# Routing of the last two batches moved one step later in the shared-expert phase, with the Vector engine's placement and block table moved behind the down accumulation

A Trainium2 kernel in raw Bass, reviewed for correctness before it was run.

## The reference

~~~python
import numpy as np
import jax
import jax.numpy as jnp
def _softmax(x, axis=-1):
    return jax.nn.softmax(x, axis=axis)
def _gelu(x):
    return jax.nn.gelu(x, approximate=True)
def _silu(x):
    return jax.nn.silu(x)
def _sigmoid(x):
    return jax.nn.sigmoid(x)
def _layernorm(x, axis=-1, eps=1e-05):
    m = jnp.mean(x, axis=axis, keepdims=True)
    v = jnp.var(x, axis=axis, keepdims=True)
    return (x - m) / jnp.sqrt(v + eps)
def _scatter_add(tgt, idx, src, axis=0):
    return tgt.at[idx].add(src)
def _segment_sum(src, seg, n):
    return jax.ops.segment_sum(src, seg, n)
kernel_name = 'mk_flamingo_gated_d1_seqx_r4_957b65'
def setup_inputs(seed: int=0):
    np.random.seed(seed)
    _w = jnp.asarray
    def _rec_inputs():
        import jax
        import jax.numpy as jnp
        _rk = jax.random.key(seed)
        x = -0.000125 + 0.9999 * jax.random.normal(jax.random.fold_in(_rk, 1), (4, 512, 512), jnp.float32)
        _lenS = 512 - jax.random.randint(jax.random.fold_in(_rk, 7), (4,), 0, max(1, 512 // 4) + 1, jnp.int32)
        _lenS2 = 1601 - jax.random.randint(jax.random.fold_in(_rk, 8), (4,), 0, max(1, 1601 // 4) + 1, jnp.int32)
        _ctx_2048P = jax.random.normal(jax.random.fold_in(_rk, 11), (4, 16, 512), jnp.float32)
        _ctx_2048c = jax.random.dirichlet(jax.random.fold_in(_rk, 511), 0.3 * jnp.ones((16,), jnp.float32), (4, 1601))
        _ctx_2048t = jnp.einsum('bsk,bkd->bsd', _ctx_2048c, _ctx_2048P)
        _ctx_2048t = _ctx_2048t * jax.lax.rsqrt(jnp.mean(jnp.square(_ctx_2048t)) + 1e-12) * 0.953939
        ctx_2048 = 1.72703e-05 + 1.00003 * (_ctx_2048t + 0.3 * jax.random.normal(jax.random.fold_in(_rk, 611), (4, 1601, 512), jnp.float32))
        _g = jax.random.normal(jax.random.fold_in(_rk, 9001), (2, 1), jnp.float32)
        _g = jnp.sign(_g) * jnp.maximum(jnp.abs(_g), 1.0) + (_g == 0) * 1.0
        g_xattn = _g[0]
        g_ffn = _g[1]
        return (x, ctx_2048, g_xattn, g_ffn)
    x, ctx_2048, g_xattn, g_ffn = _rec_inputs()
    def _L0_xattn_setup():
        import jax, jax.numpy as jnp
        import numpy as np
        DIM = 512
        NH = 16
        HD = DIM // NH
        EPS = 1e-06
        IMG_LEN = 257
        def rms_norm(x, w, eps=EPS):
            xf = x.astype(jnp.float32)
            y = xf * jax.lax.rsqrt(jnp.mean(xf * xf, axis=-1, keepdims=True) + eps)
            return y.astype(x.dtype) * w
        def linear(x, w, b):
            return jnp.einsum('blc,oc->blo', x, w) + b
        def attention(q, k, v):
            scale = 1.0 / jnp.sqrt(jnp.asarray(HD, q.dtype))
            scores = jnp.einsum('bqhd,bkhd->bhqk', q, k) * scale
            probs = jax.nn.softmax(scores, axis=-1)
            return jnp.einsum('bhqk,bkhd->bqhd', probs, v)
        key = jax.random.key(seed)
        ks = jax.random.split(key, 12)
        B, L = (2, 2048)
        s = 0.02
        inp = {'x': jax.random.normal(ks[0], (B, L, DIM), jnp.float32), 'context': jax.random.normal(ks[1], (B, 769, DIM), jnp.float32), 'q_w': jax.random.normal(ks[2], (DIM, DIM), jnp.float32) * s, 'q_b': jnp.zeros((DIM,), jnp.float32), 'k_w': jax.random.normal(ks[3], (DIM, DIM), jnp.float32) * s, 'k_b': jnp.zeros((DIM,), jnp.float32), 'v_w': jax.random.normal(ks[4], (DIM, DIM), jnp.float32) * s, 'v_b': jnp.zeros((DIM,), jnp.float32), 'k_img_w': jax.random.normal(ks[5], (DIM, DIM), jnp.float32) * s, 'k_img_b': jnp.zeros((DIM,), jnp.float32), 'v_img_w': jax.random.normal(ks[6], (DIM, DIM), jnp.float32) * s, 'v_img_b': jnp.zeros((DIM,), jnp.float32), 'o_w': jax.random.normal(ks[7], (DIM, DIM), jnp.float32) * s, 'o_b': jnp.zeros((DIM,), jnp.float32), 'norm_q_w': jnp.ones((DIM,), jnp.float32), 'norm_k_w': jnp.ones((DIM,), jnp.float32), 'norm_k_img_w': jnp.ones((DIM,), jnp.float32)}
        return inp
    _L0_xattn_all = _L0_xattn_setup()
    _L0_xattn_in = {k: v for k, v in _L0_xattn_all.items() if k in ('q_w', 'q_b', 'k_w', 'k_b', 'v_w', 'v_b', 'k_img_w', 'k_img_b', 'v_img_w', 'v_img_b', 'o_w', 'o_b', 'norm_q_w', 'norm_k_w', 'norm_k_img_w')}
    del _L0_xattn_all
    def _L0_ffn_setup():
        import jax, jax.numpy as jnp
        import numpy as np
        H = 512
        E = 8
        TOPK = 2
        I_MOE = 256
        I_SH = 1024
        def _silu_and_mul(gu):
            g, u = jnp.split(gu, 2, axis=-1)
            return jax.nn.silu(g) * u
        key = jax.random.key(seed)
        ks = jax.random.split(key, 6)
        s = lambda *sh: 1.0 / np.sqrt(sh[-2])
        hidden_states = jax.random.normal(ks[0], (2, 256, H), dtype=jnp.float32)
        w_gate = jax.random.normal(ks[1], (H, E), dtype=jnp.float32) * (1.0 / np.sqrt(H))
        w_gate_up = jax.random.normal(ks[2], (E, H, 2 * I_MOE), dtype=jnp.float32) * (1.0 / np.sqrt(H))
        w_down = jax.random.normal(ks[3], (E, I_MOE, H), dtype=jnp.float32) * (1.0 / np.sqrt(I_MOE))
        w_sh_gate_up = jax.random.normal(ks[4], (H, 2 * I_SH), dtype=jnp.float32) * (1.0 / np.sqrt(H))
        w_sh_down = jax.random.normal(ks[5], (I_SH, H), dtype=jnp.float32) * (1.0 / np.sqrt(I_SH))
        return {'hidden_states': hidden_states, 'w_gate': w_gate, 'w_gate_up': w_gate_up, 'w_down': w_down, 'w_sh_gate_up': w_sh_gate_up, 'w_sh_down': w_sh_down}
    _L0_ffn_all = _L0_ffn_setup()
    _L0_ffn_in = {k: v for k, v in _L0_ffn_all.items() if k in ('w_gate', 'w_gate_up', 'w_down', 'w_sh_gate_up', 'w_sh_down')}
    del _L0_ffn_all
    return {'x': x, 'ctx_2048': ctx_2048, 'g_xattn': g_xattn, 'g_ffn': g_ffn, 'L0_xattn_q_w': _L0_xattn_in['q_w'], 'L0_xattn_q_b': _L0_xattn_in['q_b'], 'L0_xattn_k_w': _L0_xattn_in['k_w'], 'L0_xattn_k_b': _L0_xattn_in['k_b'], 'L0_xattn_v_w': _L0_xattn_in['v_w'], 'L0_xattn_v_b': _L0_xattn_in['v_b'], 'L0_xattn_k_img_w': _L0_xattn_in['k_img_w'], 'L0_xattn_k_img_b': _L0_xattn_in['k_img_b'], 'L0_xattn_v_img_w': _L0_xattn_in['v_img_w'], 'L0_xattn_v_img_b': _L0_xattn_in['v_img_b'], 'L0_xattn_o_w': _L0_xattn_in['o_w'], 'L0_xattn_o_b': _L0_xattn_in['o_b'], 'L0_xattn_norm_q_w': _L0_xattn_in['norm_q_w'], 'L0_xattn_norm_k_w': _L0_xattn_in['norm_k_w'], 'L0_xattn_norm_k_img_w': _L0_xattn_in['norm_k_img_w'], 'L0_ffn_w_gate': _L0_ffn_in['w_gate'], 'L0_ffn_w_gate_up': _L0_ffn_in['w_gate_up'], 'L0_ffn_w_down': _L0_ffn_in['w_down'], 'L0_ffn_w_sh_gate_up': _L0_ffn_in['w_sh_gate_up'], 'L0_ffn_w_sh_down': _L0_ffn_in['w_sh_down']}
def reference(x, ctx_2048, g_xattn, g_ffn, L0_xattn_q_w, L0_xattn_q_b, L0_xattn_k_w, L0_xattn_k_b, L0_xattn_v_w, L0_xattn_v_b, L0_xattn_k_img_w, L0_xattn_k_img_b, L0_xattn_v_img_w, L0_xattn_v_img_b, L0_xattn_o_w, L0_xattn_o_b, L0_xattn_norm_q_w, L0_xattn_norm_k_w, L0_xattn_norm_k_img_w, L0_ffn_w_gate, L0_ffn_w_gate_up, L0_ffn_w_down, L0_ffn_w_sh_gate_up, L0_ffn_w_sh_down):
    import jax
    import jax.numpy as jnp
    def _L0_xattn_ref(x, context, q_w, q_b, k_w, k_b, v_w, v_b, k_img_w, k_img_b, v_img_w, v_img_b, o_w, o_b, norm_q_w, norm_k_w, norm_k_img_w):
        import jax, jax.numpy as jnp
        import numpy as np
        DIM = 512
        NH = 16
        HD = DIM // NH
        EPS = 1e-06
        IMG_LEN = 257
        def rms_norm(x, w, eps=EPS):
            xf = x.astype(jnp.float32)
            y = xf * jax.lax.rsqrt(jnp.mean(xf * xf, axis=-1, keepdims=True) + eps)
            return y.astype(x.dtype) * w
        def linear(x, w, b):
            return jnp.einsum('blc,oc->blo', x, w) + b
        def attention(q, k, v):
            scale = 1.0 / jnp.sqrt(jnp.asarray(HD, q.dtype))
            scores = jnp.einsum('bqhd,bkhd->bhqk', q, k) * scale
            probs = jax.nn.softmax(scores, axis=-1)
            return jnp.einsum('bhqk,bkhd->bqhd', probs, v)
        B, L, _ = x.shape
        ctx_img = context[:, :IMG_LEN]
        ctx_txt = context[:, IMG_LEN:]
        q = rms_norm(linear(x, q_w, q_b), norm_q_w).reshape(B, L, NH, HD)
        k = rms_norm(linear(ctx_txt, k_w, k_b), norm_k_w).reshape(B, -1, NH, HD)
        v = linear(ctx_txt, v_w, v_b).reshape(B, -1, NH, HD)
        k_img = rms_norm(linear(ctx_img, k_img_w, k_img_b), norm_k_img_w).reshape(B, -1, NH, HD)
        v_img = linear(ctx_img, v_img_w, v_img_b).reshape(B, -1, NH, HD)
        img_x = attention(q, k_img, v_img)
        txt_x = attention(q, k, v)
        out = (txt_x + img_x).reshape(B, L, DIM)
        return linear(out, o_w, o_b)
    def _L0_ffn_ref(hidden_states, w_gate, w_gate_up, w_down, w_sh_gate_up, w_sh_down):
        import jax, jax.numpy as jnp
        import numpy as np
        H = 512
        E = 8
        TOPK = 2
        I_MOE = 256
        I_SH = 1024
        def _silu_and_mul(gu):
            g, u = jnp.split(gu, 2, axis=-1)
            return jax.nn.silu(g) * u
        orig_shape = hidden_states.shape
        x = hidden_states.reshape(-1, orig_shape[-1])
        router_logits = x @ w_gate
        probs = jax.nn.softmax(router_logits, axis=-1)
        topk_w, topk_ids = jax.lax.top_k(probs, TOPK)
        topk_w = topk_w / jnp.sum(topk_w, axis=-1, keepdims=True)
        combine = jnp.sum(topk_w[..., None] * jax.nn.one_hot(topk_ids, E, dtype=x.dtype), axis=1)
        gu = jnp.einsum('th,ehf->etf', x, w_gate_up)
        act = _silu_and_mul(gu)
        eo = jnp.einsum('eti,eih->eth', act, w_down)
        routed = jnp.einsum('te,eth->th', combine, eo)
        shared = _silu_and_mul(x @ w_sh_gate_up) @ w_sh_down
        return (routed + shared).reshape(orig_shape)
    x = x + jnp.tanh(g_xattn[0]) * _L0_xattn_ref(_layernorm(x, axis=-1), ctx_2048, L0_xattn_q_w, L0_xattn_q_b, L0_xattn_k_w, L0_xattn_k_b, L0_xattn_v_w, L0_xattn_v_b, L0_xattn_k_img_w, L0_xattn_k_img_b, L0_xattn_v_img_w, L0_xattn_v_img_b, L0_xattn_o_w, L0_xattn_o_b, L0_xattn_norm_q_w, L0_xattn_norm_k_w, L0_xattn_norm_k_img_w)
    x = x + jnp.tanh(g_ffn[0]) * _L0_ffn_ref(_layernorm(x, axis=-1), L0_ffn_w_gate, L0_ffn_w_gate_up, L0_ffn_w_down, L0_ffn_w_sh_gate_up, L0_ffn_w_sh_down)
    return x
_drawn_inputs = setup_inputs
def setup_inputs(seed=0):
    import zlib
    import numpy as np
    out = dict(_drawn_inputs(seed))
    spreads = {'L0_xattn_q_b': (0.0, 0.365),
     'L0_xattn_k_b': (0.0, 0.8),
     'L0_xattn_v_b': (0.0, 0.1),
     'L0_xattn_k_img_b': (0.0, 0.8),
     'L0_xattn_v_img_b': (0.0, 0.1),
     'L0_xattn_o_b': (0.0, 0.1),
     'L0_xattn_norm_q_w': (1.0, 0.6),
     'L0_xattn_norm_k_w': (1.0, 0.6),
     'L0_xattn_norm_k_img_w': (1.0, 0.6)}
    factors = {}
    for name, (base, spread) in spreads.items():
        noise = np.random.default_rng([zlib.crc32(name.encode()), seed]).standard_normal(out[name].shape)
        drawn = base * np.exp(spread * noise) if base else spread * noise
        out[name] = jnp.asarray(drawn.astype(out[name].dtype))
    for name, factor in factors.items():
        out[name] = (out[name] * factor).astype(out[name].dtype)
    return out
~~~

## The kernel before

This version passed the check below.

Parts that the change does not touch are left out, as marked.

~~~python
import numpy as np
from contextlib import ExitStack
import concourse.bass as bass
from concourse import mybir
F32 = mybir.dt.float32
F32R = mybir.dt.float32r
U32 = mybir.dt.uint32
ACT = mybir.ActivationFunctionType
ALU = mybir.AluOpType
AX = mybir.AxisListType
NB = 4
D = 512
LQ = 512
NTXT, NIMG = 1344, 257
NK = NTXT + NIMG
NKP = NK + 1
NKT = 13
SCALE = 1.0 / float(np.sqrt(np.float32(32.0)))
NE = 8
NG = 4 * NB
NT = 4 * NB
CAP = NB * LQ
NBLK = 2 * CAP // 256 + NE - 1
NCH = 7 * NB
WQ, WK, WV, WKI, WVI = range(5)
QB, QNW, KB, KNW, VB, KIB, KINW, VIB = range(8)
# ... lines 27 to 29 left out
def program(nc, ap, ctx):
    pe, dve, act, pool, sp = nc.tensor, nc.vector, nc.scalar, nc.gpsimd, nc.sync
    def sem(name):
        return ctx.enter_context(nc.semaphore(name))
    def sb(stack, name, shape, dt):
        return stack.enter_context(nc.sbuf_tensor(name, shape, dt))
# ... lines 36 to 39 left out
    ps = ctx.enter_context(nc.psum_tensor("ps", [128, 8, 512], F32))
    KHd = nc.dram_tensor("KHd", (NB, D, NKP), F32).ap()
    KLd = nc.dram_tensor("KLd", (NB, D, NKP), F32).ap()
    Vd = nc.dram_tensor("Vd", (NB, NK, D), F32).ap()
    QHd = nc.dram_tensor("QHd", (NB, D, LQ), F32).ap()
    QLd = nc.dram_tensor("QLd", (NB, D, LQ), F32).ap()
    Xg = nc.dram_tensor("Xg", (NE * CAP, D), F32).ap()
    Yg = nc.dram_tensor("Yg", (256 * NBLK, D), F32).ap()
# ... lines 48 to 144 left out
    CH = [(0, 512), (512, 1024), (1024, NTXT), (NTXT, NKP)]
# ... lines 146 to 155 left out
    ORDER_MAX = max_order()
    def rows_ra(G):
        return 64 + 65 * G + 4 * sum(x < G for x in (5, 9, 13))
    KPART = [(0, 1280), (1280, NKP)]
# ... lines 160 to 637 left out
    P = [sb(p2, f"P{i}", [128, 4, LQ], F32) for i in range(4)]
# ... lines 639 to 651 left out
    ON_POOL = (0, 1, 2, 4, 6, 7, 8)
    BANKS_RA = (0, 1, 5)
    NSTEP = NKT * NG + 2
    LASTG = NKT * (NG - 1)
# ... lines 656 to 666 left out
    PLAN = [unit_plan(3)] + [unit_plan(0)] * NG
# ... lines 668 to 673 left out
    def sum_no(G, kt):
        return 6 * G + max(1, ON_POOL.index(kt))
    def slot(G, kt):
        return (NKT * G + kt) % 4
# ... lines 678 to 741 left out
    def pe_attend():
# ... lines 743 to 796 left out
        for step in range(NSTEP):
# ... lines 798 to 803 left out
            upto = [at + sum(plan[:i]) for i in range(8)]
            def place(i):
                units(G + 1, upto[i], plan[i])
            def weighing():
# ... lines 808 to 827 left out
            if kt == 0:
                weighing()
                place(0)
                totalling()
                place(1)
                place(2)
                for j in range(4):
                    if G < NG:
                        score(G, kt, j)
                    place(3 + j)
            else:
                if G < NG:
                    score(G, kt, 0)
                place(0)
                if G < NG:
                    score(G, kt, 1)
                place(1)
                if kt == 12 and more:
                    pe.wait_ge(d_mn, 4 * (G + 2))
                    pe_mrow(ra_bank())
                    ra += 1
                if not late:
                    weighing()
                place(2)
                if G < NG:
                    score(G, kt, 2)
                place(3)
                if G < NG:
                    score(G, kt, 3)
                place(4)
                if late:
                    weighing()
                totalling()
                place(5)
            if G in (5, 9, 13) and kt in (1, 2):
                for t in (2 * kt - 2, 2 * kt - 1):
# ... lines 864 to 870 left out
            if kt:
                place(6)
        for t in range(4):
            pe.wait_ge(a_ath, NG + t)
# ... lines 875 to 961 left out
    def dve_attend():
# ... lines 963 to 1017 left out
        G = NG - 1
# ... lines 1019 to 1042 left out
    def pool_attend():
# ... lines 1044 to 1047 left out
            pool.wait_ge(s_st[i], 128 + 32 * 14)
            pool.wait_ge(s_v[i], 16 * 26)
        def add(G, kt):
            i = ON_POOL.index(kt)
            if i == 0:
                return
            x = P[slot(G, 0)] if i == 1 else sacc
            pool.wait_ge(a_exp, exp_no(G, kt, 3))
            if i == 1:
                if G:
                    pool.wait_ge(p_tot, 8 * G - 3)
            else:
                pool.wait_ge(g_sum, 6 * G + i - 1)
            pool.tensor_tensor(sacc[:], x[:], P[slot(G, kt)][:], ALU.add).then_inc(g_sum, 1)
        def image_total(G):
            ot, rt = ot2[:, G % 2, :], rt2[:, G % 2, :]
            pool.wait_ge(a_si, G + 1)
            pool.wait_ge(a_txt, 2 * G + 2)
            pool.tensor_tensor(ot, ot, si[:], ALU.mult).then_inc(g_oi, 1)
            pool.wait_ge(d_oi, G + 1)
            pool.tensor_tensor(rt, rt, si[:], ALU.mult).then_inc(g_oi, 1)
        def normalise(G):
            ot, rt = ot2[:, G % 2, :], rt2[:, G % 2, :]
            pool.wait_ge(g_oi, 4 * G + 2)
            pool.tensor_tensor(oi[:], oi[:], ot, ALU.add).then_inc(g_oi, 1)
            pool.wait_ge(g_oi, 4 * G + 3)
            pool.wait_ge(d_inv, 4 * G + 4)
            pool.tensor_tensor(oi[:], oi[:], rt, ALU.mult).then_inc(g_oi, 1)
        def split(G):
            pool.wait_ge(a_ath, G + 1)
            if G >= 4 and G % 4 == 0:
                pool.wait_ge(p_ra, rows_ra(G + 2) + 1)
            pool.tensor_tensor(aTl[:, G % 4, :], oi[:], aTh[:, G % 4, :].bitcast(F32), ALU.subtract).then_inc(g_atl, 1)
        for step in range(NSTEP):
            G, kt = divmod(step, NKT)
            if G < NG and kt - 1 in ON_POOL:
                add(G, kt - 1)
            if kt == 1 and 1 <= G < NG:
                image_total(G - 1)
            if step == 6:
                for i, src in enumerate((ot2, rt2)):
                    k = slice(2 * i, 2 * i + 2)
                    pool.wait_ge(a_woh, i + 1)
                    pool.tensor_tensor(Wol[:, k], src[:], Woh[:, k].bitcast(F32), ALU.subtract).then_inc(g_wol, 1)
            if kt == 12 and 1 <= G < NG:
                normalise(G - 1)
            if kt == 0 and G >= 2 and G - 2 < NG - 1:
                split(G - 2)
    sp_attend()
    pe_attend()
    act_attend()
    dve_attend()
    pool_attend()
    p2.close()
    p12.close()
    p3 = ExitStack()
    guh.append(sb(p3, "guh1", [128, 4, 512], F32R)[:])
    gul.append(sb(p3, "gul1", [128, 4, 512], F32R)[:])
    dnh.append(sb(p3, "dnh1", [128, 2, 512], F32R)[:])
    dnl.append(sb(p3, "dnl1", [128, 2, 512], F32R)[:])
    gur = [sb(p3, "gur0", [128, 4, 512], F32)]
    dnr = [sb(p3, "dnr0", [128, 2, 512], F32)]
    ah = [Qst[0][:, 0:2, :], Qst[0][:, 2:4, :]]
    al = [sb(p3, f"al{i}", [128, 2, 512], F32R) for i in range(2)]
    sg = sb(p3, "sg", [128, 2, 512], F32)
    af = sb(p3, "af", [128, 2, 512], F32)
    gtr = sb(p3, "gtr", [128, 4, NE], F32)
    gth = sb(p3, "gth", [128, 4, NE], F32R)
    gtl = sb(p3, "gtl", [128, 4, NE], F32R)
    cst = sb(p3, "cst", [128, 384], F32)
    lg = sb(p3, "lg", [128, NT, NE], F32)
    lm = sb(p3, "lm", [128, NT, NE], F32)
    li = sb(p3, "li", [128, NT, NE], U32)
    ixf = sb(p3, "ixf", [128, NT, 2], F32)
    hot = sb(p3, "hot", [128, 4, 2, NE], F32)
    both = sb(p3, "both", [128, 4, NE], F32)
    run = sb(p3, "run", [128, NT + 1, NE], F32)
    rank = sb(p3, "rank", [128, 4, NE], F32)
    posf = sb(p3, "posf", [128, NT, 2], F32)
    pos = sb(p3, "pos", [128, NT, 2], U32)
    ypos = sb(p3, "ypos", [128, NT, 2], U32)
    shift = sb(p3, "shift", [128, NE], F32)
    wt = sb(p3, "wt", [128, NT, 6], F32)
    tab = sb(p3, "tab", [128, 6, NBLK], F32)
    tabw = sb(p3, "tabw", [128, NBLK, NE], F32)
    row_e = sb(p3, "row_e", [1, NBLK], U32)
    row_r = sb(p3, "row_r", [1, NBLK], U32)
    xTh23 = sb(p3, "xTh23", [128, 2, 4, 512], F32R)
    xTl23 = sb(p3, "xTl23", [128, 2, 4, 512], F32R)
    UPPER, ONES = cst[:, 0:128], cst[:, 128:256]
    IOTA, EBASE, STEPS = cst[:, 256:264], cst[:, 264:272], cst[:, 272:280]
    BELOW = cst[:, 280:344].rearrange("p (e f) -> p e f", e=NE)
    BLOCK = cst[:, 344:344 + NBLK]
    p3a = ExitStack()
    xn3 = sb(p3a, "xn3", [128, 8, D], F32)
    lrow = sb(p3a, "lrow", [NE, 512], F32)
    xTh01 = sb(p3a, "xTh01", [128, 2, 4, 512], F32R)
    xTl01 = sb(p3a, "xTl01", [128, 2, 4, 512], F32R)
    xTh = [xTh01[:, 0], xTh01[:, 1], xTh23[:, 0], xTh23[:, 1]]
    xTl = [xTl01[:, 0], xTl01[:, 1], xTl23[:, 0], xTl23[:, 1]]
    p3a.close()
    p3b = ExitStack()
    gur.append(sb(p3b, "gur1", [128, 4, 512], F32))
    dnr.append(sb(p3b, "dnr1", [128, 2, 512], F32))
    xg = [sb(p3b, "xg0", [128, 2, D], F32)]
    sr = sb(p3b, "sr", [128, 2, 256], F32)
    xg.append(sb(p3b, "xg1", [128, 2, D], F32))
    xh = sb(p3b, "xh", [128, 2, 4, 128], F32R)
    xl = sb(p3b, "xl", [128, 2, 4, 128], F32R)
    fr = sb(p3b, "fr", [128, 2, 256], F32)
    th = sb(p3b, "th", [128, 2, 2, 128], F32R)
    tl = sb(p3b, "tl", [128, 2, 2, 128], F32R)
    yr = sb(p3b, "yr", [128, 2, D], F32)
    hots = sb(p3b, "hots", [128, 2 * NT, NE], F32)
    yposf = sb(p3b, "yposf", [128, 2 * NT], F32)
    gat = sb(p3b, "gat", [128, 4, D], F32)
    NTILE = 2 * NBLK
    NSET = 8 + NBLK
    TAIL = 4 + NBLK
    def tb_of(z):
        return z % 2 + 2 * (z // 8)
    def set_of(z):
        return z // 2 if z < 8 else TAIL + (z - 8) // 2
    def raw_slot(q):
        return q % 2 if q >= 4 else 0
    def raw_loads(q):
        return q if q <= 4 else (4 + (q - 4) // 2 if q % 2 == 0 else (q - 3) // 2)
    def gu_landed(q):
        return 16 * sum(1 if 4 <= p < TAIL else 2 for p in range(1, q + 1) if raw_slot(p) == raw_slot(q))
    def raw_before(q):
        return q - 1 if q <= 4 else q - 2
    def gu_used(q):
        if q < 4:
            return p_up, 8 * q + 8
        if q < TAIL:
            return p_g, 2 * (q - 4) + 2
        return p_up, 32 + 8 * (q - TAIL) + 8
    def dn_used(q):
        if q < 4:
            return p_dn, 8 * q + 8
        if q < TAIL:
            return p_y, 2 * (q - 4) + 2
        return p_dn, 32 + 8 * (q - TAIL) + 8
    ACROSS = {(0, 0): (4,), (0, 1): (5, 6), (0, 2): (7,), (2, 0): (8,), (2, 1): (9,), (2, 2): (10,), (2, 3): (11,),
              (3, 0): (12,), (3, 1): (13,), (3, 2): (14,), (3, 3): (15,)}
    ROUTE_STEP = (0, 1, 3, 4)
    def across_bank(k):
        return (6, 4, 5)[k % 3] if k < 8 else 6
    def across_before(k):
        return k - 3 if k < 8 else (6 if k == 8 else k - 1)
    def gathered(r):
        return min(2 * NT, 5 * r)
    def sp_ffn():
        sp.wait_ge(d_rs, 8)
        sp.wait_ge(g_atl, 15)
        sp.dma_start(cst[:], ap["cst"]).then_inc(s_c3, 16)
        sp.dma_start(gtr[:], ap["w_gate"].rearrange("(k p) n -> p k n", p=128)).then_inc(s_c3, 16)
        gu_shared = ap["w_sh_gate_up"].rearrange("(k p) (h f) -> p k h f", p=128, h=2)
        gu_routed = ap["w_gate_up"].rearrange("e (k p) f -> p e k f", p=128)
        dn_routed = ap["w_down"].rearrange("e (k p) h -> p e k h", p=128)
        xg_blocks = Xg.rearrange("(n t p) d -> p n t d", t=2, p=128)
        def load_gu(q):
            s = raw_slot(q)
            if q >= 2 and q != 5:
                sp.wait_ge(a_gu, raw_before(q))
                sp.wait_ge(g_gu, raw_before(q))
            if 4 <= q < TAIL:
                e = sp.value_load(row_e[0:1, q - 4:q - 3], min_val=0, max_val=NE - 1)
                sp.dma_start(gur[s][:], gu_routed[:, bass.ds(e, 1)].rearrange("p e k f -> p (e k) f")).then_inc(s_gur[s], 16)
            else:
                y = q if q < 4 else q - TAIL
                for h in range(2):
                    sp.dma_start(gur[s][:, :, 256 * h:256 * h + 256], gu_shared[:, :, h, 256 * y:256 * y + 256]).then_inc(s_gur[s], 16)
        def load_dn(q):
            s = raw_slot(q)
            if q >= 2 and q != 5:
                sp.wait_ge(a_dn, raw_before(q))
                sp.wait_ge(g_dn, raw_before(q))
            if 4 <= q < TAIL:
                e = sp.value_load(row_e[0:1, q - 4:q - 3], min_val=0, max_val=NE - 1)
                sp.dma_start(dnr[s][:], dn_routed[:, bass.ds(e, 1)].rearrange("p e k h -> p (e k) h")).then_inc(s_dnr[s], 16)
            else:
                y = q if q < 4 else q - TAIL
                sp.dma_start(dnr[s][:], ap["w_sh_down"][256 * y:256 * y + 256, :].rearrange("(k p) h -> p k h", p=128)).then_inc(s_dnr[s], 16)
        def load_rows(i):
            if i >= 2:
                sp.wait_ge(p_x, 2 * (i - 1))
            r = sp.value_load(row_r[0:1, i:i + 1], min_val=0, max_val=8 * NE - 1)
            sp.dma_start(xg[i % 2][:], xg_blocks[:, bass.ds(r, 1)].rearrange("p n t d -> p (n t) d")).then_inc(s_xg[i % 2], 16)
        def store_rows(j):
            sp.wait_ge(d_y, j + 1)
            sp.dma_start(Yg[128 * j:128 * j + 128, :], yr[:, j % 2, :]).then_inc(s_y[j % 2], 16)
        for q in range(1, 4):
            load_gu(q)
            load_dn(q)
        sp.wait_ge(d_tab, 12)
        load_gu(4)
        load_dn(4)
        for tb in range(NB):
            sp.wait_ge(s_scat[tb], 128)
        load_rows(0)
        load_gu(5)
        load_dn(5)
        sp.wait_ge(p_up, 32)
        load_rows(1)
        for i in range(NBLK):
            load_gu(i + 6)
            if i + 2 < NBLK:
                load_rows(i + 2)
            for j in (2 * i - 3, 2 * i - 2):
                if j >= 0:
                    store_rows(j)
            load_dn(i + 6)
        for j in (NTILE - 3, NTILE - 2, NTILE - 1):
            store_rows(j)
        for q in (NSET - 2, NSET - 1):
            load_gu(q)
            load_dn(q)
        for k in range(NT):
            sp.wait_ge(d_ga, 2 * k + 2)
            if k >= 8:
                sp.wait_ge(d_acc, 4 * (14 + k // 4 - 2) + k % 4 + 1)
            sp.dma_start(ap["out"].rearrange("b (t p) d -> p (b t) d", p=128)[:, k, :], acc[:, k, :]).then_inc(s_out, 16)
        sp.wait_ge(s_out, 16 * NT)
    def pe_ffn():
        pe.wait_ge(d_rs, 8)
        def across(k):
            pe.wait_ge(d_xn3, k + 1)
            if across_before(k) >= 0:
                pe.wait_ge(a_xt, across_before(k) + 1)
                pe.wait_ge(d_xt, across_before(k) + 1)
            for g in range(4):
                ins = pe.transpose(ps[:, across_bank(k), 128 * g:128 * g + 128], xn3[:, k % 8, 128 * g:128 * g + 128], ident[:])
            ins.then_inc(p_xt, 1)
        def gate_or_up(z, f, half):
            tb, q = tb_of(z), set_of(z)
            w, c0, i = q % 2, 256 * half + 128 * f, 2 * f + half
            if z % 2 == 0 and i == 0:
                pe.wait_ge(a_early, 3) if q == 0 else pe.wait_ge(a_gu, q)
                pe.wait_ge(d_early, 3) if q == 0 else pe.wait_ge(g_gu, q)
            if z < 2 and i == 0:
                pe.wait_ge(a_xt, 4 * tb + 4)
                pe.wait_ge(d_xt, 4 * tb + 4)
            if z == 8:
                if f == 0:
                    pe.wait_ge(a_xh, NTILE)
                    pe.wait_ge(d_xl, NTILE)
                else:
                    pe.wait_ge(d_m, NTILE)
            elif z:
                pe.wait_ge(d_af if half else a_sg, 2 * (z - 1) + f + 1)
            for kk in range(4):
                ins = mm3(ps[:, i, :], guh[w][:, kk, c0:c0 + 128], gul[w][:, kk, c0:c0 + 128],
                          xTh[tb][:, kk, :], xTl[tb][:, kk, :], kk == 0, kk == 3)
            ins.then_inc(p_up, 1)
        def down(z):
            q = set_of(z)
            s, w = z % 2, q % 2
            if z % 2 == 0 and q:
                pe.wait_ge(a_dn, q)
                pe.wait_ge(g_dn, q)
            pe.wait_ge(a_ah, 2 * z + 2)
            pe.wait_ge(d_al, 2 * z + 2)
            for t in range(4):
                use = 4 * z + t
                if z == 8 and t < 2:
                    pe.wait_ge(d_y, NTILE)
                elif use >= 2:
                    pe.wait_ge(d_acc, use - 1)
                for kk in range(2):
                    ins = mm3(ps[:, 4 + use % 2, :], ah[s][:, kk, 128 * t:128 * t + 128], al[s][:, kk, 128 * t:128 * t + 128],
                              dnh[w][:, kk, :], dnl[w][:, kk, :], kk == 0, kk == 1)
                ins.then_inc(p_dn, 1)
        def route(tb):
            if tb == 0:
                pe.wait_ge(d_gt, 1)
                pe.wait_ge(s_c3, 32)
            else:
                pe.wait_ge(d_pos, 4 * tb)
            pe.wait_ge(a_xt, 4 * tb + 4)
            pe.wait_ge(d_xt, 4 * tb + 4)
            for kk in range(4):
                ins = mm3(ps[0:NE, 7, :], gth[:, kk, :], gtl[:, kk, :], xTh[tb][:, kk, :], xTl[tb][:, kk, :], kk == 0, kk == 3)
            ins.then_inc(p_rt, 1)
        def logits_across(tb):
            pe.wait_ge(d_lr, tb + 1)
            for t in range(4):
                ins = pe.transpose(ps[:, 7, NE * t:NE * t + NE], lrow[:, 128 * t:128 * t + 128], ident[0:NE, 0:NE])
            ins.then_inc(p_lg, 1)
        def prefix(tb):
            pe.wait_ge(d_hot, 2 * tb + 2)
# ... lines 1339 to 1394 left out
        for z in range(8):
            for f in range(2):
                for half in range(2):
                    i = 2 * f + half
                    gate_or_up(z, f, half)
                    for k in ACROSS.get((z, i), ()):
                        across(k)
                    if z in ROUTE_STEP:
                        tb = ROUTE_STEP.index(z)
                        if i == 0:
                            route(tb)
# ... lines 1406 to 1519 left out
    def dve_ffn():
# ... lines 1521 to 1555 left out
            dve.wait_ge(p_rt, tb + 1)
            if tb:
                dve.wait_ge(p_lg, tb)
            dve.tensor_copy(lrow[:], ps[0:NE, 7, :]).then_inc(d_lr, 1)
        def wide(v, shape):
            return v.broadcast_to(shape)
        def choose(tb):
            k0 = 4 * tb
            dve.wait_ge(p_lg, tb + 1)
            dve.tensor_copy(lg[:, k0:k0 + 4, :].rearrange("p k e -> p (k e)"), ps[:, 7, 0:4 * NE]).then_inc(d_lg, 1)
            dve.wait_ge(d_lg, tb + 1)
            for k in range(k0, k0 + 4):
                dve.max(lm[:, k, :], lg[:, k, :]).then_inc(d_max, 1)
            for k in range(k0, k0 + 4):
                dve.wait_ge(d_max, k + 1)
                dve.max_index(li[:, k, :], lm[:, k, :], lg[:, k, :]).then_inc(d_idx, 1)
            dve.wait_ge(d_idx, 5 * tb + 4)
            dve.tensor_copy(ixf[:, k0:k0 + 4, :], li[:, k0:k0 + 4, 0:2]).then_inc(d_idx, 1)
            dve.wait_ge(d_idx, 5 * tb + 5)
            if tb == 0:
                dve.wait_ge(s_c3, 32)
            dve.tensor_tensor(hot[:], wide(IOTA.unsqueeze(1).unsqueeze(1), [128, 4, 2, NE]),
                              wide(ixf[:, k0:k0 + 4, :].unsqueeze(3), [128, 4, 2, NE]), ALU.is_equal).then_inc(d_hot, 1)
            dve.wait_ge(d_hot, 2 * tb + 1)
            dve.tensor_tensor(both[:], hot[:, :, 0, :], hot[:, :, 1, :], ALU.add).then_inc(d_hot, 1)
            dve.wait_ge(d_hot, 2 * tb + 2)
            for t in range(4):
                k = k0 + t
                dve.wait_ge(d_run, k + 1)
                dve.tensor_tensor(run[:, k + 1, :], run[:, k, :], both[:, t, :], ALU.add).then_inc(d_run, 1)
        def place(tb):
            k0 = 4 * tb
            dve.wait_ge(p_pf, tb + 1)
            dve.tensor_tensor(rank[:], ps[:, 7, 64:96].rearrange("p (k e) -> p k e", k=4),
                              wide(EBASE.unsqueeze(1), [128, 4, NE]), ALU.add).then_inc(d_pos, 1)
            dve.wait_ge(d_pos, 4 * tb + 1)
            dve.tensor_tensor(hot[:], hot[:], wide(rank[:].unsqueeze(2), [128, 4, 2, NE]), ALU.mult).then_inc(d_pos, 1)
            dve.wait_ge(d_pos, 4 * tb + 2)
            dve.tensor_reduce(posf[:, k0:k0 + 4, :], hot[:], axis=AX.X, op=ALU.add).then_inc(d_pos, 1)
            dve.wait_ge(d_pos, 4 * tb + 3)
            dve.tensor_copy(pos[:, k0:k0 + 4, :], posf[:, k0:k0 + 4, :]).then_inc(d_pos, 1)
        def table():
            count, blocks, first = tab[:, 0, 0:NE], tab[:, 1, 0:NE], tab[:, 2, 0:NE]
            after, base, inner = tab[:, 3, :], tab[:, 4, :], tab[:, 5, :]
            w8 = tabw[:, 0:NE, :]
            dve.wait_ge(p_pf, 4)
            dve.tensor_copy(count, ps[:, 7, 128:136]).then_inc(d_tab, 1)
            dve.wait_ge(d_tab, 1)
            dve.tensor_tensor(w8, wide(count.unsqueeze(2), [128, NE, NE]), wide(STEPS.unsqueeze(1), [128, NE, NE]), ALU.is_gt).then_inc(d_tab, 1)
            dve.wait_ge(d_tab, 2)
            dve.tensor_reduce(blocks, w8, axis=AX.X, op=ALU.add).then_inc(d_tab, 1)
            dve.wait_ge(d_tab, 3)
            dve.tensor_tensor(w8, wide(blocks.unsqueeze(1), [128, NE, NE]), BELOW, ALU.mult).then_inc(d_tab, 1)
            dve.wait_ge(d_tab, 4)
            dve.tensor_reduce(first, w8, axis=AX.X, op=ALU.add).then_inc(d_tab, 1)
            dve.wait_ge(d_tab, 5)
            dve.tensor_tensor(tabw[:], wide(BLOCK.unsqueeze(2), [128, NBLK, NE]), wide(first.unsqueeze(1), [128, NBLK, NE]), ALU.is_ge).then_inc(d_tab, 1)
            dve.wait_ge(d_tab, 6)
            dve.tensor_reduce(after, tabw[:], axis=AX.X, op=ALU.add).then_inc(d_tab, 1)
            dve.wait_ge(d_tab, 7)
            dve.tensor_tensor(tabw[:], tabw[:], wide(first.unsqueeze(1), [128, NBLK, NE]), ALU.mult).then_inc(d_tab, 1)
            dve.wait_ge(d_tab, 8)
            dve.tensor_reduce(base, tabw[:], axis=AX.X, op=ALU.max).then_inc(d_tab, 1)
            dve.wait_ge(d_tab, 9)
            dve.tensor_tensor(inner, BLOCK, base, ALU.subtract).then_inc(d_tab, 1)
            dve.tensor_scalar(row_e[:], after[0:1], -1.0, None, ALU.add).then_inc(d_tab, 1)
            dve.wait_ge(d_tab, 10)
            dve.tensor_scalar(inner, inner, 7.0, -8.0, ALU.min, ALU.add).then_inc(d_tab, 1)
            dve.wait_ge(d_tab, 12)
            dve.scalar_tensor_tensor(row_r[:], after[0:1], 8.0, inner[0:1], ALU.mult, ALU.add).then_inc(d_tab, 1)
            dve.scalar_tensor_tensor(shift[:], first, 256.0, EBASE, ALU.mult, ALU.subtract).then_inc(d_tab, 1)
        def results_at():
            dve.wait_ge(d_tab, 14)
            dve.tensor_tensor(hots[:], wide(IOTA.unsqueeze(1), [128, 2 * NT, NE]),
                              wide(ixf[:].rearrange("p k s -> p (k s)").unsqueeze(2), [128, 2 * NT, NE]), ALU.is_equal).then_inc(d_ypos, 1)
            dve.wait_ge(d_ypos, 1)
            dve.tensor_tensor(hots[:], hots[:], wide(shift[:].unsqueeze(1), [128, 2 * NT, NE]), ALU.mult).then_inc(d_ypos, 1)
            dve.wait_ge(d_ypos, 2)
            dve.tensor_reduce(yposf[:], hots[:], axis=AX.X, op=ALU.add).then_inc(d_ypos, 1)
            dve.wait_ge(d_ypos, 3)
            dve.tensor_tensor(ypos[:].rearrange("p k s -> p (k s)"), yposf[:], posf[:].rearrange("p k s -> p (k s)"), ALU.add).then_inc(d_ypos, 1)
        def weights(stage):
            if stage == 0:
                dve.wait_ge(d_max, NT)
                dve.tensor_sub(wt[:, :, 0], lm[:, :, 1], lm[:, :, 0]).then_inc(d_wt, 1)
            else:
                dve.wait_ge(a_we, 1)
                dve.tensor_scalar(wt[:, :, 2], wt[:, :, 1], 1.0, None, ALU.add).then_inc(d_wt, 1)
                dve.wait_ge(d_wt, 2)
                dve.reciprocal(wt[:, :, 3], wt[:, :, 2]).then_inc(d_wt, 1)
                dve.wait_ge(d_wt, 3)
                dve.tensor_scalar(wt[:, :, 4], wt[:, :, 3], tg[:, 1:2], None, ALU.mult).then_inc(d_wt, 1)
                dve.wait_ge(d_wt, 4)
                dve.tensor_tensor(wt[:, :, 5], wt[:, :, 4], wt[:, :, 1], ALU.mult).then_inc(d_wt, 1)
        def rows_low(j):
            dve.wait_ge(a_xh, j + 1)
            dve.tensor_sub(xl[:, j % 2], ps[:, j % 2, :].rearrange("p (g s) -> p g s", g=4), xh[:, j % 2].bitcast(F32)).then_inc(d_xl, 1)
        def rows_product(j):
            dve.wait_ge(a_s, j + 1)
            if j >= 2:
                dve.wait_ge(p_a, j - 1)
            dve.tensor_tensor(fr[:, j % 2, :], sr[:, j % 2, :], ps[:, 2 + j % 2, 256:512], ALU.mult).then_inc(d_m, 1)
        def product_low(j):
            dve.wait_ge(a_th, j + 1)
            dve.tensor_sub(tl[:, j % 2], ps[:, 6 + j % 2, 0:256].rearrange("p (g s) -> p g s", g=2), th[:, j % 2].bitcast(F32)).then_inc(d_tl, 1)
        def rows_out(j):
            dve.wait_ge(p_y, j + 1)
            if j >= 2:
                dve.wait_ge(s_y[j % 2], 16 * (j // 2))
            dve.tensor_copy(yr[:, j % 2, :], ps[:, 4 + j % 2, :]).then_inc(d_y, 1)
        def add_gathered(r):
            for g in range(gathered(r - 1), gathered(r)):
                k = g // 2
                dve.wait_ge(s_gat[g % 4], 16 * (g // 4 + 1))
                if g == 0:
                    dve.wait_ge(d_wt, 5)
                if g % 2:
                    dve.wait_ge(d_ga, g)
                z = 6 + k // 4 if k < 8 else max([x for x in range(8, 8 + r) if tb_of(x) == k // 4], default=None)
                if z is not None:
                    dve.wait_ge(d_acc, 4 * z + k % 4 + 1)
                dve.scalar_tensor_tensor(acc[:, k, :], gat[:, g % 4, :], wt[:, k, 4 + g % 2:5 + g % 2], acc[:, k, :], ALU.mult, ALU.add).then_inc(d_ga, 1)
        normed(0)
        normed(1)
        for k in range(4):
            across(k)
        dve.wait_ge(a_gt, 1)
        dve.tensor_sub(gtl[:], gtr[:], gth[:].bitcast(F32)).then_inc(d_gt, 1)
        dve.memset(run[:, 0, :], 0.0).then_inc(d_run, 1)
        for z in range(8):
            if z in (2, 3):
                normed(4 * z)
                normed(4 * z + 1)
            for f in range(2):
                for half in range(2):
                    i = 2 * f + half
                    if z in ROUTE_STEP and i < 2:
                        tb = ROUTE_STEP.index(z)
                        if i == 0:
                            route(tb)
                    for k in ACROSS.get((z, i), ()):
                        across(k)
                products(z, f)
                if f == 0 and z in ROUTE_STEP:
                    choose(ROUTE_STEP.index(z))
            if z in ROUTE_STEP:
                place(ROUTE_STEP.index(z))
                if z == 4:
                    table()
            if z == 7:
                rows_low(0)
            if z:
                down(z - 1)
        down(7)
        for j in range(NTILE):
            if j + 1 < NTILE:
                rows_low(j + 1)
            rows_product(j)
            if j >= 1:
                product_low(j - 1)
            if j >= 2:
                rows_out(j - 2)
            if j == 6:
                weights(0)
            if j == 8:
                weights(1)
            if j == 10:
                results_at()
        product_low(NTILE - 1)
        for z in range(8, 16):
            for f in range(2):
                products(z, f)
                if z == 8:
                    rows_out(NTILE - 2 + f)
            if z > 8:
                down(z - 1)
                add_gathered(z - 8)
        down(15)
    def pool_ffn():
        pool.wait_ge(d_rs, 8)
        def gu_low(q):
            pool.wait_ge(a_gu, q)
            pool.tensor_tensor(gul[q % 2], gur[raw_slot(q)][:], guh[q % 2].bitcast(F32), ALU.subtract).then_inc(g_gu, 1)
        def dn_low(q):
            pool.wait_ge(a_dn, q)
            pool.tensor_tensor(dnl[q % 2], dnr[raw_slot(q)][:], dnh[q % 2].bitcast(F32), ALU.subtract).then_inc(g_dn, 1)
        def scatter(tb):
            if tb == 0:
                pool.wait_ge(s_zero, 16 * NG)
            pool.wait_ge(d_pos, 4 * tb + 4)
            for k in range(4 * tb, 4 * tb + 4):
                for s in range(2):
                    pool.indirect_dma_start(Xg, bass.IndirectOffsetOnAxis(pos[:, k, s:s + 1], 0), xn3[:, k % 8, :], None).then_inc(s_scat[tb], 16)
        def gather(g):
            if g == 0:
                pool.wait_ge(d_ypos, 4)
                for i in range(2):
                    pool.wait_ge(s_y[i], 16 * NBLK)
            if g >= 4:
                pool.wait_ge(d_ga, g - 3)
            k, s = divmod(g, 2)
            pool.indirect_dma_start(gat[:, g % 4, :], None, Yg, bass.IndirectOffsetOnAxis(ypos[:, k, s:s + 1], 0)).then_inc(s_gat[g % 4], 16)
        gu_low(1)
        scatter(0)
        dn_low(1)
        scatter(1)
        gu_low(2)
        dn_low(2)
        scatter(2)
        gu_low(3)
        scatter(3)
        dn_low(3)
        gu_low(4)
        for i in range(NBLK):
            gu_low(i + 5)
            dn_low(i + 4)
        dn_low(TAIL)
        done = 0
        for z in range(8, 16):
            q = set_of(z)
            if z % 2 == 0 and q + 1 < NSET:
                gu_low(q + 1)
            while done < min(2 * NT, 5 * (z - 8) + 4):
                gather(done)
                done += 1
            if z % 2 and q + 1 < NSET:
                dn_low(q + 1)
    sp_ffn()
    pe_ffn()
    act_ffn()
    dve_ffn()
    pool_ffn()
    p3b.close()
    p3.close()
def kernel(**inputs):
    import concourse.bacc as _bacc
    from concourse.bass_utils import run_bass_kernel_spmd as _run
    def X(n):
        return np.asarray(inputs[n])
    c = X("ctx_2048")
    ctxT = np.ascontiguousarray(np.concatenate([c[:, NIMG:], c[:, :NIMG]], axis=1).transpose(0, 2, 1))
    ind = np.zeros((4, NKP), np.float32)
    ind[0:2, :NTXT] = 1.0
    ind[2:4, NTXT:] = 1.0
    cst = np.zeros((128, 384), np.float32)
    cst[:, 0:128] = np.triu(np.ones((128, 128), np.float32), 1)
    cst[:, 128:256] = 1.0
    cst[:, 256:264] = np.arange(NE)
    cst[:, 264:272] = CAP * np.arange(NE)
    cst[:, 272:280] = 256 * np.arange(NE)
    cst[:, 280:344] = np.tril(np.ones((NE, NE), np.float32), -1).reshape(-1)
    cst[:, 344:344 + NBLK] = np.arange(NBLK)
    arrays = {
        "x": X("x"), "ctxT": ctxT, "g_xattn": X("g_xattn"), "g_ffn": X("g_ffn"),
        "ident": np.eye(128, dtype=np.float32), "ind": ind,
        "cst": cst, "zeros": np.zeros((CAP // 2, D), np.float32),
        "w_gate": X("L0_ffn_w_gate"), "w_gate_up": X("L0_ffn_w_gate_up"), "w_down": X("L0_ffn_w_down"),
        "w_sh_gate_up": X("L0_ffn_w_sh_gate_up"), "w_sh_down": X("L0_ffn_w_sh_down"),
    }
    for n in ("q_b", "k_b", "v_b", "k_img_b", "v_img_b", "o_b", "norm_q_w", "norm_k_w", "norm_k_img_w"):
        arrays[n] = X("L0_xattn_" + n)
    for n in ("q_w", "k_w", "v_w", "k_img_w", "v_img_w", "o_w"):
        arrays[n + "T"] = np.ascontiguousarray(X("L0_xattn_" + n).T)
    nc = _bacc.Bacc("TRN2", target_bir_lowering=False, num_devices=1)
    ins, ap = {}, {}
    for name, a in arrays.items():
        a = np.ascontiguousarray(a)
        ins["in_" + name] = a
        ap[name] = nc.dram_tensor("in_" + name, a.shape, mybir.dt.from_np(a.dtype), kind="ExternalInput").ap()
    ap["out"] = nc.dram_tensor("out_0", (NB, LQ, D), F32, kind="ExternalOutput").ap()
    flamingo_program(nc, ap)
    r = _run(nc, [ins], core_ids=[0])
    return r.results[0]["out_0"]
~~~

## The change

The router work of batches 2 and 3 moves from shared steps 3 and 4 to steps 4 and 5, so that it no longer shares a step with the transposes of `ACROSS`. On the Vector engine, `place` and the final `table()` now follow `down(z - 1)`. TensorE therefore gets its accumulator banks back sooner, and the Vector engine does not sit waiting for the prefix matmul first. The routing results are still ready before the routed blocks begin after step 7.

~~~diff
--- before.py
+++ after.py
@@ -1189,9 +1189,9 @@
             return p_y, 2 * (q - 4) + 2
         return p_dn, 32 + 8 * (q - TAIL) + 8
     ACROSS = {(0, 0): (4,), (0, 1): (5, 6), (0, 2): (7,), (2, 0): (8,), (2, 1): (9,), (2, 2): (10,), (2, 3): (11,),
               (3, 0): (12,), (3, 1): (13,), (3, 2): (14,), (3, 3): (15,)}
-    ROUTE_STEP = (0, 1, 3, 4)
+    ROUTE_STEP = (0, 1, 4, 5)
     def across_bank(k):
         return (6, 4, 5)[k % 3] if k < 8 else 6
     def across_before(k):
         return k - 3 if k < 8 else (6 if k == 8 else k - 1)
@@ -1697,16 +1697,16 @@
                         across(k)
                 products(z, f)
                 if f == 0 and z in ROUTE_STEP:
                     choose(ROUTE_STEP.index(z))
-            if z in ROUTE_STEP:
-                place(ROUTE_STEP.index(z))
-                if z == 4:
-                    table()
             if z == 7:
                 rows_low(0)
             if z:
                 down(z - 1)
+            if z in ROUTE_STEP:
+                place(ROUTE_STEP.index(z))
+                if z == 5:
+                    table()
         down(7)
         for j in range(NTILE):
             if j + 1 < NTILE:
                 rows_low(j + 1)
~~~

## The check

The check is the build for the chip, then a run in the instruction-level simulator with its race detector on. The run must end, and the outputs must be finite and agree with the reference within bounds. The ways it can end:

A. it passes
B. a data race: two accesses to the same memory (SBUF, PSUM or DRAM) that nothing orders, a PSUM bank conflict among them
C. a semaphore race: a wait that different increments can meet, or an increment or clear that is not ordered with a wait and can change what the wait sees
D. deadlock or hang: instructions wait on each other for ever, whether the build finds the cycle, the simulator stops, or the run times out
E. NaN or inf turns up in an output or on the way
F. wrong values: finite, but they differ from the reference by more than the check allows
G. a read of memory that was never written or still holds another tile's data, or an access out of bounds
H. the build refuses the kernel: no space, an operand or instruction that the hardware rules do not allow, or a check of the builder such as low-precision accumulation
I. the chip stops the program with an error

## The review, before the run

**Step map.** `ROUTE_STEP.index(z)` gives batches 0, 1, 2, 3 at z = 0, 1, 4, 5. The test `if z == 5: table()` matches batch 3. The transposes for k = 8..15 finish at z = 2 and 3, and `route` waits `a_xt`/`d_xt` at `4 * tb + 4`. Its inputs are ready, and `xTh23`/`xTl23` are not overlaid.

**PSUM bank 7.** `route(tb)` waits `d_pos >= 4 * tb`, so the previous `place` has read columns 64:96. `table()` reads 128:136. The next user of the bank is the routed rows, which need data that SP fetches only after `d_tab >= 12`. Safe.

**`hot`, `lrow`, `run`.** `choose(tb + 1)` still follows `place(tb)` on the Vector engine, which waits `d_pos` between its steps. `lrow` is protected by `p_lg`. Safe.

**Pool order.** `scatter(2)` now waits for the end of z = 4, and `gu_low(3)` stands behind it; TensorE needs that at z = 6. `scatter(3)` waits for the end of z = 5, and `dn_low(3)` behind it is needed by `down(6)` in step 7. No cycle appears.

**TensorE against Vector.** The old order needed the prefix matmul before the end of TensorE's `down(z - 1)`. The new Vector order waits first for `p_dn`, which does not depend on `place`. Safe.

**ScalarE.** The split of set 4 cannot start before `p_up` reaches 24, and its load now waits for a table built at the end of z = 5. A hang would need that split to precede the last `ah` of z = 5 in ScalarE's order. That code is not shown, and this is unlikely.

**Overlay of `xn3`.** `gur1`, `dnr1` and `xg0` take its place. SP writes them only after all four `s_scat` reach 128. `xg1` waits `p_up >= 32`. Safe.

**The table's consumers on SP.** The increments of `d_tab` are:
- 1 `count`, 2 `w8`, 3 `blocks`, 4 `w8`, 5 `first`
- 6 `tabw`, 7 `after`, 8 `tabw`, 9 `base`
- 10 `inner`, 11 `row_e`, 12 `inner`
- 13 `row_r`, 14 `shift`

SP waits only `sp.wait_ge(d_tab, 12)`. That covers `row_e` but not `row_r`, which `load_rows(0)` reads with `sp.value_load(row_r[0:1, i:i+1], ...)`.

Before the change another path supplied the order. `load_dn(4)` waits `a_dn >= 3`. The split of set 3 reuses `dnh[1]`, so it must follow `p_dn >= 16`. TensorE's tile 15 waits `d_acc >= 14`, and those accumulations belong to the Vector engine's `down(3)`. In the old text `table()` stood before `down(3)` in step 4, so `row_r` came before all of it.

Now `table()` runs after `down(4)` in step 5, so `d_acc >= 14` is reached long before it. The latest of the other waits SP passes before `load_rows(0)` are:
- `a_gu >= 3`, which needs `p_up` 16, the end of z = 3.
- `g_gu >= 3`, which stands behind `scatter(2)`.
- `g_dn >= 3` and `s_scat[3] >= 128`, which stand behind `d_pos` 16, given by `place(3)` just before `table()`.

None of these follows increment 13. `load_rows(0)` has no wait of its own, since `if i >= 2` excludes it. `load_rows(1)` is covered by `p_up >= 32`, because step 7 needs Vector results of step 6.

The write of `row_r` and SP's first read of it are therefore unordered. In time the read probably comes much later, behind eight scatters, so the value would be right. A detector that follows semaphores should still report it. The exits are a hidden ScalarE order that puts the split of set 3 behind step-6 Vector results, or a detector that ignores register loads.

**Numerics.** The arithmetic is unchanged.

Least trusted: `sp.wait_ge(d_tab, 12)` against the `row_r` read in `load_rows(0)`.

Chances: A 0.24, B 0.62, C 0.03, D 0.06, E 0.01, F 0.02, G 0.01, H 0.005, I 0.005.

Forecast: B

## The result

The version failed with a data race.

~~~text
RaceCondition: Single-core race (core 0)
READ(row_r) without proper synchronization with prior op WRITE(row_r) which is DVE instruction #1971, but this READ is only synchronized with DVE instructions through #1970.
Prior Instruction I-21983 : DVE TensorScalarPtr wait:S[d_tab]>=12 out=[dt.uint32@row_r_set:[[23, 1], [1, 23]]] in=[dt.float32@tab_set+69:[[138, 1], [1, 23]], 8, dt.float32@tab_set+115:[[138, 1], [1, 23]]] op0=AluOpType.mult reverse0=False op1=AluOpType.add reverse1=False apply_transpose=False is_tensor_scalar_addr=False is_scalar_tensor_tensor=True is_tensor_tensor_scan=False negate_second_output=False  update:S[d_tab]++1
Current Instruction I-16324 :  SP TensorLoad wait:S[s_scat3]>=128 out=[R[SP_tmp_load_row_r_16323]] in=[dt.uint32@row_r_set:[[23, 1], [1, 1]]] 
~~~

## The repair

A later version passed the same check. Against the failing version:

~~~diff
--- before.py
+++ after.py
@@ -1234,19 +1234,19 @@
                 sp.wait_ge(p_x, 2 * (i - 1))
             r = sp.value_load(row_r[0:1, i:i + 1], min_val=0, max_val=8 * NE - 1)
             sp.dma_start(xg[i % 2][:], xg_blocks[:, bass.ds(r, 1)].rearrange("p n t d -> p (n t) d")).then_inc(s_xg[i % 2], 16)
         def store_rows(j):
             sp.wait_ge(d_y, j + 1)
             sp.dma_start(Yg[128 * j:128 * j + 128, :], yr[:, j % 2, :]).then_inc(s_y[j % 2], 16)
         for q in range(1, 4):
             load_gu(q)
             load_dn(q)
-        sp.wait_ge(d_tab, 12)
+        sp.wait_ge(d_tab, 13)
         load_gu(4)
         load_dn(4)
         for tb in range(NB):
             sp.wait_ge(s_scat[tb], 128)
         load_rows(0)
         load_gu(5)
         load_dn(5)
         sp.wait_ge(p_up, 32)
         load_rows(1)
~~~

## Why

**The fault.** SP passes `sp.wait_ge(d_tab, 12)` and later reads `row_r` in `load_rows(0)`. The write of `row_r` is the thirteenth increment of `d_tab`, so the wait stops one short.

The increments in `table()` count out as follows:
- 1 `count`, 2 `w8`, 3 `blocks`, 4 `w8`, 5 `first`.
- 6 `tabw`, 7 `after`, 8 `tabw`, 9 `base`.
- 10 `inner`, 11 `row_e`, 12 the second `inner`.
- 13 `row_r`, 14 `shift`.

Twelve covers `row_e`, which `load_gu(4)` and `load_dn(4)` read. It does not cover `row_r`. The write itself stands behind `dve.wait_ge(d_tab, 12)`, so at value 12 both SP's wait and the write of `row_r` are released together.

**The message.** The prior instruction is a `TensorScalarPtr` with `wait:S[d_tab]>=12`, output `row_r` and `update:S[d_tab]++1`. That is `dve.scalar_tensor_tensor(row_r[:], after[0:1], 8.0, ...)`. The reader is an SP `TensorLoad` of one element at the start of `row_r`, with `wait:S[s_scat3]>=128`. That is `load_rows(0)`, directly after the loop of `s_scat` waits. The read is ordered with DVE `through #1970`, and the write is `#1971`. This fits an order that ends at the twelfth increment.

**Why the version before passed with the same 12.** Its `table()` stood in step 4, before `down(3)`. The Vector engine runs its instructions in program order, so anything that followed `down(3)` also followed the write of `row_r`. SP got there through `load_dn(4)`, which waits `a_dn` at 3:
- The split of set 3 refills `dnh[1]`, and `dn_used(1)` is `p_dn` at 16.
- `p_dn` reaches 16 with tile 15 of TensorE's `down`, which waits `pe.wait_ge(d_acc, use - 1)`, that is `d_acc` at 14.
- `d_acc` takes four increments per step of `down`, so 13 to 16 belong to `down(3)`.

After the change `table()` runs in step 5, behind `down(4)`. `d_acc` at 14 comes from step 4 and now precedes `table()`. SP's other waits do not help. `a_gu` at 3 goes back to step 4, before `table()`. `g_dn` at 3 and `s_scat[3]` at 128 go back to `d_pos` at 16, given by `place(3)`, which stands before `table()`.

By this reasoning either half of the change would have broken this path. With the new `ROUTE_STEP` and its `z == 5` test, but the calls left before `down(z - 1)`, `table()` in step 5 would still follow `down(3)`. With the move alone, `table()` would follow `down(3)` inside step 4. Neither half was run alone, and the hidden ScalarE order could still supply another path in either case.

**The repair.** Its one line raises the wait to `sp.wait_ge(d_tab, 13)`. All increments of `d_tab` come from the Vector engine in order, so 13 means the instruction that wrote `row_r` has completed. Every later `load_rows` follows on the same SP stream. This is a cure: it adds the missing order between writer and reader. The new `ROUTE_STEP` and the new place of `table()` both stay. They exposed the short wait; the number 12 was already one short before.

**Not settled.** The ScalarE code that refills `dnh` is not shown, so the old covering path is an inference from `dn_used` and the waits around it. The tool shows only that the order now ends one instruction too early.

## On a chip

It could do harm on a chip: the Trainium skill, "Trainium Architecture — The Big Picture", states that the engines run in parallel and synchronise only through semaphores, and no semaphore holds SP back until `row_r` is written. SP could then use whatever that memory held before as the block index of `xg_blocks` and load the wrong rows. In the code SP still has two loads to issue and the scatters to wait for before the read, so the single late write would probably land in time; no chip run is shown.

## The review in hindsight

The review named the fault and the letter. The deciding step was to number all fourteen increments of `d_tab` and compare them with each SP reader: "That covers `row_e` but not `row_r`". It then asked why the same wait had been enough before, and found the path through `a_dn`, `p_dn` and `d_acc >= 14` to `down(3)`. Setting that against the new place of `table()` showed the path was gone.

It also went through SP's remaining waits and found that "None of these follows increment 13". Both exits it kept open, a hidden ScalarE order and a detector that ignores register loads, were closed by the run.

It treated the two edits as one; on the visible code either of them alone, with the `z == 5` test counted as part of the `ROUTE_STEP` edit, breaks that path.

## What to carry to other kernels

When a producer is moved later in its engine's program, recount every wait on its semaphore against the exact increment that writes each buffer the waiter reads. Here one wait served two readers, and the number fitted only the first. A wait that is one short can pass the race detector as long as some other chain of semaphores reaches a later instruction of the producer's engine. Find that chain and check that the move keeps it, or give the reader a wait that names its own write.
